# A change to a kernel

A Trainium2 kernel in Tile for eight cores. Each change is traced through the code before it is run; then its result is given, and at the end why.

## The inputs

From the reference program:

~~~python
kernel_name = 'mk_conv_seq_d1_conv_nchw512_372756'
_drawn_inputs = setup_float32
def setup_float32(seed: int = 0):
    np.random.seed(seed)
    _w = jnp.asarray
    def _rec_inputs():
        import jax
        import jax.numpy as jnp
        _gk = jax.random.key(0)
        x = 7.22e-05 + 1 * jax.random.normal(jax.random.fold_in(_gk, 1), (16, 512, 32, 32), jnp.float32)
        return x
    x = _rec_inputs()
    def _L0_conv_setup():
        import jax, jax.numpy as jnp
        import numpy as np
        NUM_GROUPS = 32
        EPS = 1e-06
        NUM_HEADS = 8
        def group_norm32(x, gamma, beta):
            b, c, h, w = x.shape
            xf = x.astype(jnp.float32).reshape(b, NUM_GROUPS, -1)
            mean = xf.mean(axis=-1, keepdims=True)
            var = xf.var(axis=-1, keepdims=True)
            xn = ((xf - mean) * jax.lax.rsqrt(var + EPS)).reshape(b, c, h, w)
            xn = xn * gamma[None, :, None, None] + beta[None, :, None, None]
            return xn.astype(x.dtype)
        key = jax.random.key(0)
        ks = jax.random.split(key, 4)
        b, c, h, w = (16, 512, 32, 32)
        x = jax.random.normal(ks[0], (b, c, h, w), dtype=jnp.float32)
        w_qkv = jax.random.normal(ks[1], (3 * c, c), dtype=jnp.float32) * (1.0 / np.sqrt(c))
        b_qkv = jnp.zeros((3 * c,), dtype=jnp.float32)
        w_proj = jax.random.normal(ks[2], (c, c), dtype=jnp.float32) * (1.0 / np.sqrt(c))
        b_proj = jnp.zeros((c,), dtype=jnp.float32)
        gamma = jnp.ones((c,), dtype=jnp.float32)
        beta = jnp.zeros((c,), dtype=jnp.float32)
        return {'x': x, 'w_qkv': w_qkv, 'b_qkv': b_qkv, 'w_proj': w_proj, 'b_proj': b_proj, 'gamma': gamma, 'beta': beta}
    _L0_conv_all = _L0_conv_setup()
    _L0_conv_in = {k: v for k, v in _L0_conv_all.items() if k in ('w_qkv', 'b_qkv', 'w_proj', 'b_proj', 'gamma', 'beta', )}
    del _L0_conv_all
    return {
        "x": x,
        "L0_conv_w_qkv": _L0_conv_in["w_qkv"],
        "L0_conv_b_qkv": _L0_conv_in["b_qkv"],
        "L0_conv_w_proj": _L0_conv_in["w_proj"],
        "L0_conv_b_proj": _L0_conv_in["b_proj"],
        "L0_conv_gamma": _L0_conv_in["gamma"],
        "L0_conv_beta": _L0_conv_in["beta"],
    }
def setup_float32(seed=0):
    import zlib
    import numpy as np
    out = dict(_drawn_inputs(seed))
    spreads = {'L0_conv_b_qkv': (0.0, 0.1),
     'L0_conv_b_proj': (0.0, 0.1),
     'L0_conv_gamma': (1.0, 0.2),
     'L0_conv_beta': (0.0, 0.1)}
    factors = {}
    for name, (base, spread) in spreads.items():
        noise = np.random.default_rng([zlib.crc32(name.encode()), seed]).standard_normal(out[name].shape)
        drawn = base * np.exp(spread * noise) if base else spread * noise
        out[name] = jnp.asarray(drawn.astype(out[name].dtype))
    for name, factor in factors.items():
        out[name] = (out[name] * factor).astype(out[name].dtype)
    return out
def setup_inputs():
    return {k: jnp.asarray(v).astype(jnp.bfloat16) for k, v in setup_float32(0).items()}
~~~

## The kernel

This version passes the check below.

~~~python
import concourse.bass as bass
import concourse.tile as tile
from concourse import mybir
from concourse.masks import make_identity
from concourse.libnrt import PhysicalAddress
from concourse.kernels.custom_comms.operand import get_peer_info
BF = mybir.dt.bfloat16
F32 = mybir.dt.float32
ACT = mybir.ActivationFunctionType
OP = mybir.AluOpType
ET = mybir.EngineType
L2P = {PhysicalAddress.from_phys(p).to_logical(): PhysicalAddress.from_phys(p) for p in range(128)}
NB = 2
NT = 4
HW = 1024
SCALE = 0.125
EPS = 1e-6
SLICES = {0: [(0, 512), (512, 512)], 1: [(0, 512), (512, 256), (768, 256)]}
def input_shard_spec():
    return {"x": (("core_a", "core_b", "hbm"), None, None, None)}
class Step:
    __slots__ = ("b", "si", "n0", "ns", "pair", "ms", "unit")
class Unit:
    __slots__ = ("b", "si", "n0", "ns", "pair", "steps", "idx", "ptiles")
def build_units():
    units = []
    for b in range(NB):
        combos = []
        for si, (n0, ns) in enumerate(SLICES[b]):
            for pair in range(4):
                combos.append((si, n0, ns, pair))
        for si, n0, ns, pair in combos:
            u = Unit()
            u.b, u.si, u.n0, u.ns, u.pair, u.idx = b, si, n0, ns, pair, len(units)
            u.steps = []
            u.ptiles = {}
            units.append(u)
    steps = []
    for u in units:
        per = 512 // u.ns
        for m0 in range(0, 8, per):
            s = Step()
            s.b, s.si, s.n0, s.ns, s.pair, s.unit = u.b, u.si, u.n0, u.ns, u.pair, u
            s.ms = list(range(m0, m0 + per))
            u.steps.append(len(steps))
            steps.append(s)
    return units, steps
def kernel(tc, ins, outs):
    nc = tc.nc
    out = outs[0]
    x, wqkv, bqkv = ins["x"], ins["L0_conv_w_qkv"], ins["L0_conv_b_qkv"]
    wproj, bproj = ins["L0_conv_w_proj"], ins["L0_conv_b_proj"]
    gamma, beta = ins["L0_conv_gamma"], ins["L0_conv_beta"]
    units, steps = build_units()
    pieces = [(b, si, n0, ns) for b in range(NB) for si, (n0, ns) in enumerate(SLICES[b])]
    land = {}
    for b, si, n0, ns in pieces:
        land[b, si] = nc.dram_tensor(f"land_{b}_{si}", [8, 128, NT * ns], BF)
    from contextlib import ExitStack
    with ExitStack() as st:
        def pool(name, bufs=1, **kw):
            return st.enter_context(tc.tile_pool(name=name, bufs=bufs, **kw))
        const = pool("const")
        psS = pool("psS", 2, space=bass.MemoryType.PSUM)
        psA = pool("psA", 1, space=bass.MemoryType.PSUM)
        psM = pool("psM", 2, space=bass.MemoryType.PSUM)
        ppool = pool("ppool", 20)
        work = pool("work", 2)
        opool = pool("opool", 3)
        xs = [const.tile([128, NT, HW], BF, name=f"x{b}") for b in range(NB)]
        xn = [const.tile([128, NT, HW], BF, name=f"xn{b}") for b in range(NB)]
        wT = const.tile([128, NT, 1536], BF, name="wT")
        wpT = const.tile([128, NT, 512], BF, name="wpT")
        qk = [[const.tile([128, 2, HW], BF, name=f"qk{b}_{p}") for p in range(4)] for b in range(NB)]
        vv = [[const.tile([128, 8, 65], BF, name=f"v{b}_{m}") for m in range(8)] for b in range(NB)]
        ident = const.tile([128, 128], BF, name="ident")
        gmat = const.tile([128, 128], F32, name="gmat")
        par = const.tile([24, 128], BF, name="par")
        parT = const.tile([128, 24], F32, name="parT")
        bvb = const.tile([128, 512], BF, name="bvb")
        rzall = const.tile([128, 128], F32, name="rzall")
        def xsrc(b, t):
            return x[b, t * 128:(t + 1) * 128].rearrange("p h w -> p (h w)")
        for t in range(NT):
            nc.sync.dma_start(out=xs[0][:, t], in_=xsrc(0, t))
        nc.gpsimd.dma_start(out=par[0:4], in_=gamma.rearrange("(t p) -> t p", p=128))
        nc.gpsimd.dma_start(out=par[4:8], in_=beta.rearrange("(t p) -> t p", p=128))
        nc.gpsimd.dma_start(out=par[8:12], in_=bproj.rearrange("(t p) -> t p", p=128))
        nc.gpsimd.dma_start(out=par[12:24], in_=bqkv.rearrange("(t p) -> t p", p=128))
        for k in range(NT):
            nc.sync.dma_start(out=wT[:, k, 0:1024], in_=wqkv[0:1024, k * 128:(k + 1) * 128], transpose=True)
        for k in range(NT):
            nc.sync.dma_start(out=wT[:, k, 1024:1536], in_=wqkv[1024:1536, k * 128:(k + 1) * 128], transpose=True)
        for k in range(NT):
            nc.sync.dma_start(out=wpT[:, k, :], in_=wproj[:, k * 128:(k + 1) * 128], transpose=True)
        nc.sync.dma_start(out=bvb[:], in_=bqkv[1024:1536].rearrange("(a n) -> a n", a=1).to_broadcast([128, 512]))
        nc.sync.dma_start(out=xs[1][:], in_=x[1].rearrange("(t p) h w -> p t (h w)", p=128))
        st.enter_context(tc.manual_schedule(engines={ET.PE, ET.DVE, ET.Activation, ET.Pool}))
        make_identity(nc, ident[:])
        nc.gpsimd.memset(gmat[:], 1.0 / 16)
        nc.gpsimd.affine_select(out=gmat[:].rearrange("p (g j) -> p g j", j=16), in_=gmat[:].rearrange("p (g j) -> p g j", j=16),
                                pattern=[[-16, 8], [0, 16]], compare_op=OP.is_ge, fill=0.0, base=0, channel_multiplier=1)
        nc.gpsimd.affine_select(out=gmat[:].rearrange("p (g j) -> p g j", j=16), in_=gmat[:].rearrange("p (g j) -> p g j", j=16),
                                pattern=[[16, 8], [0, 16]], compare_op=OP.is_ge, fill=0.0, base=15, channel_multiplier=-1)
        for b in range(NB):
            for m in range(8):
                nc.gpsimd.memset(vv[b][m][:, :, 64:65], 1.0)
        def mm_tile(shape, dtype, name):
            return psM.tile(shape, dtype, name=name, tag="mm")
        ptp = mm_tile([128, 24], BF, "ptp")
        nc.tensor.transpose(ptp[:], par[:], ident[0:24, 0:24])
        nc.vector.tensor_copy(parT[:], ptp[:])
        gT, bT, bpT, bqT = parT[:, 0:4], parT[:, 4:8], parT[:, 8:12], parT[:, 12:24]
        ab = [None, None]
        st2s = [const.tile([128, NT, 2], F32, name=f"st2_{b}") for b in range(NB)]
        abt = [const.tile([128, 2, NT], F32, name=f"ab{b}") for b in range(NB)]
        def stat_tile(b, t):
            def go():
                if b == 0 and t == 1:
                    junk = work.tile([128, HW], BF, name="junk")
                    nc.scalar.activation(junk[:], xs[b][:, t], ACT.Identity, scale=1.0 / HW, accum_out=st2s[b][:, t, 0:1])
                    nc.scalar.activation(junk[:], xs[b][:, t], ACT.Square, scale=1.0 / 32, accum_out=st2s[b][:, t, 1:2])
                    return
                bs = work.tile([128, 2, 6], F32, name="bs")
                for h in range(2):
                    nc.vector.bn_stats(bs[:, h], xs[b][:, t, h * 512:(h + 1) * 512])
                nc.vector.bn_aggr(st2s[b][:, t], bs[:].rearrange("p a f -> p (a f)"))
                mt = st2s[b][:, t, 0:1]
                nc.vector.scalar_tensor_tensor(st2s[b][:, t, 1:2], mt, mt, st2s[b][:, t, 1:2], op0=OP.mult, op1=OP.add)
            return go
        def stat_fin(b):
            st2 = st2s[b]
            gp = mm_tile([128, NT, 2], F32, "gp")
            nc.tensor.matmul(gp[:].rearrange("p t k -> p (t k)"), gmat[:], st2[:].rearrange("p t k -> p (t k)"), start=True, stop=True)
            gs = work.tile([128, NT, 2], F32, name="gs")
            nc.vector.tensor_copy(gs[:], gp[:])
            var = work.tile([128, NT], F32, name="var")
            nc.vector.tensor_tensor(var[:], gs[:, :, 0], gs[:, :, 0], op=OP.mult)
            nc.vector.tensor_tensor(var[:], gs[:, :, 1], var[:], op=OP.subtract)
            nc.vector.tensor_scalar(var[:], var[:], 0.0, EPS, op0=OP.max, op1=OP.add)
            rstd = work.tile([128, NT], F32, name="rstd")
            ri = rstd[:].bitcast(mybir.dt.int32)
            nc.vector.tensor_scalar(ri, var[:].bitcast(mybir.dt.int32), 1, None, op0=OP.logical_shift_right)
            nc.vector.tensor_scalar(ri, ri, -1, 0x5F3759DF, op0=OP.mult, op1=OP.add)
            tmp = work.tile([128, NT], F32, name="tmp")
            for _ in range(3):
                nc.vector.tensor_tensor(tmp[:], rstd[:], rstd[:], op=OP.mult)
                nc.vector.scalar_tensor_tensor(tmp[:], tmp[:], -0.5, var[:], op0=OP.mult, op1=OP.mult)
                nc.vector.scalar_tensor_tensor(rstd[:], tmp[:], 1.5, rstd[:], op0=OP.add, op1=OP.mult)
            a, bb = abt[b][:, 0], abt[b][:, 1]
            nc.vector.tensor_tensor(a, rstd[:], gT, op=OP.mult)
            nc.vector.tensor_tensor(bb, gs[:, :, 0], a, op=OP.mult)
            nc.vector.tensor_tensor(bb, bT, bb, op=OP.subtract)
        def xnorm(b, t):
            a, bb = abt[b][:, 0], abt[b][:, 1]
            if b == 0 and t == 1:
                nc.scalar.activation(xn[b][:, t], xs[b][:, t], ACT.Identity, bias=bb[:, t:t + 1], scale=a[:, t:t + 1])
            elif b == 0:
                nc.vector.tensor_scalar(xn[b][:, t], xs[b][:, t], a[:, t:t + 1], bb[:, t:t + 1], op0=OP.mult, op1=OP.add)
            else:
                nc.gpsimd.tensor_scalar(xn[b][:, t], xs[b][:, t], a[:, t:t + 1], bb[:, t:t + 1], op0=OP.mult, op1=OP.add)
        for t in range(NT):
            stat_tile(0, t)()
        stat_fin(0)
        for t in (0, 2, 3, 1):
            xnorm(0, t)
        KORD = (0, 2, 3, 1)
        def f_qk(b, pair, which, half):
            def go():
                ps = mm_tile([128, 512], F32, "qkps")
                ot = which * 4 + pair
                for k in KORD:
                    nc.tensor.matmul(ps[:], wT[:, k, ot * 128:(ot + 1) * 128], xn[b][:, k, half * 512:(half + 1) * 512],
                                     start=(k == KORD[0]), stop=(k == KORD[-1]))
                nc.vector.tensor_scalar(qk[b][pair][:, which, half * 512:(half + 1) * 512], ps[:], bqT[:, ot:ot + 1], None, op0=OP.add)
            return go
        def f_v(b, m):
            def go():
                ps = mm_tile([128, 512], F32, "vps")
                for k in range(NT):
                    nc.tensor.matmul(ps[:], xn[b][:, k, m * 128:(m + 1) * 128], wT[:, k, 1024:1536],
                                     start=(k == 0), stop=(k == NT - 1))
                nc.vector.tensor_tensor(vv[b][m][:, :, 0:64], ps[:].rearrange("p (h d) -> p h d", d=64),
                                        bvb[:].rearrange("p (h d) -> p h d", d=64), op=OP.add)
            return go
        o_tiles = {}
        oT_tiles = {}
        avs = {}
        zoff = [0]
        def f_av(u, e, j):
            nt = u.ns // 128
            def go():
                if j == 0:
                    avs[u.idx, e] = psA.tile([128, 2, 512], F32, name="av", tag="av")
                av = avs[u.idx, e]
                for m in range(8):
                    pt, off = u.ptiles[m]
                    for r in range(2):
                        nc.tensor.matmul(av[:, r, j * 65:(j + 1) * 65], pt[64 * r:64 * r + 64, e, off + j * 128: off + (j + 1) * 128],
                                         vv[u.b][m][64 * r:64 * r + 64, u.pair * 2 + e, :], start=(m == 0), stop=(m == 7))
                if j == nt - 1:
                    z0 = zoff[0]
                    zoff[0] += nt
                    rz = rzall[:, z0:z0 + nt]
                    os = work.tile([128, nt, 65], F32, name="os", tag="os")
                    osf = os[:].rearrange("p n d -> p (n d)")
                    nc.vector.tensor_copy(osf, av[:, 0, 0:nt * 65])
                    nc.vector.tensor_tensor(osf, osf, av[:, 1, 0:nt * 65], op=OP.add)
                    nc.vector.reciprocal(rz, os[:, :, 64])
                    if e == 0:
                        o_tiles[u.idx] = opool.tile([128, nt, 128], BF, name="o", tag="o")
                    nc.vector.tensor_tensor(o_tiles[u.idx][:, :, e * 64:(e + 1) * 64], os[:, :, 0:64],
                                            rz.rearrange("p (n a) -> p n a", a=1).to_broadcast([128, nt, 64]), op=OP.mult)
            return go
        def f_tr(u):
            nt = u.ns // 128
            def go():
                key = (u.b, u.si)
                if key not in oT_tiles:
                    oT_tiles[key] = opool.tile([128, 4, u.ns], BF, name=f"oT{u.ns}", tag="oT")
                tp = mm_tile([128, u.ns], BF, "trps")
                for j in range(nt):
                    nc.tensor.transpose(tp[:, j * 128:(j + 1) * 128], o_tiles[u.idx][:, j], ident[:])
                nc.vector.tensor_copy(oT_tiles[key][:, u.pair], tp[:])
            return go
        y_tiles = {}
        def f_proj(b, si, n0, ns, ct):
            def go():
                key = (b, si)
                if ct == 0:
                    y_tiles[key] = opool.tile([128, NT, ns], BF, name=f"y{ns}", tag="y")
                ps = mm_tile([128, ns], F32, "pjps")
                for k in range(NT):
                    nc.tensor.matmul(ps[:], wpT[:, k, ct * 128:(ct + 1) * 128], oT_tiles[key][:, k], start=(k == 0), stop=(k == NT - 1))
                nc.vector.scalar_tensor_tensor(y_tiles[key][:, ct], ps[:], bpT[:, ct:ct + 1], xs[b][:, ct, n0:n0 + ns], op0=OP.add, op1=OP.add)
                if ct == NT - 1:
                    send(b, si, n0, ns)
            return go
        piece_no = {(b, si): i for i, (b, si, _, _) in enumerate(pieces)}
        cc = st.enter_context(tc.collective(replica_groups=[list(range(8))], shared_outs=[l[:] for l in land.values()], sems=len(pieces)))
        first = [True]
        def send(b, si, n0, ns):
            recv = cc.sems[piece_no[b, si]]
            y = y_tiles[b, si]
            ld = land[b, si]
            for arm in tc.SwitchCoreId(engines=[ET.Pool, ET.SP], n=128):
                r = arm.logical % 8
                base = arm.logical - r
                if r != 0:
                    pi = get_peer_info(arm.pa, L2P[base])
                    cc.remote_dma(ld[r], y[:].rearrange("p t n -> p (t n)"), remote_sem=recv, pid=pi.peer_pid,
                                  routing_id=pi.peer_routing_id, dma_engine_mask=pi.peer_dma_mask)
                else:
                    if first[0]:
                        cc.wait_entry_barrier(synchronizes=[])
                    tot = sum(bin(get_peer_info(L2P[base + q], arm.pa).peer_dma_mask).count("1") for q in range(1, 8))
                    nc.sync.dma_start(out=out[b].rearrange("(t p) h w -> p t (h w)", p=128)[:, :, n0:n0 + ns], in_=y[:])
                    cc.wait_inc(recv, tot, acquire=[ld[:]])
                    for q in range(1, 8):
                        nc.sync.dma_start(out=out[q * 2 + b].rearrange("(t p) h w -> p t (h w)", p=128)[:, :, n0:n0 + ns],
                                          in_=ld[q].rearrange("p (t n) -> p t n", t=NT))
            first[0] = False
        MM = 0.263
        fill = []
        avq = []
        other = {}
        nsteps = len(steps)
        first_unit = {}
        for u in units:
            first_unit.setdefault((u.b, u.pair), u.steps[0])
        bstart = {0: 0, 1: min(u.steps[0] for u in units if u.b == 1)}
        def add(rel, dl, cost, fn):
            fill.append([rel, dl, len(fill), cost, fn])
        B1REL = 32
        for b in range(NB):
            for pair in range(4):
                if b == 0 and pair == 0:
                    continue
                dl = first_unit[b, pair] - 2
                for half in range(2):
                    for which in (1, 0):
                        late = 8 if (b == 0 and half == 1 and which == 0) else 0
                        add(0 if b == 0 else B1REL, dl + late - (0 if late else 3 - (half * 2 + 1 - which)), 4 * MM, f_qk(b, pair, which, half))
            for m in range(8):
                add(0 if b == 0 else B1REL, bstart[b] + 7 - (7 - m), 4 * MM, f_v(b, m))
        lastu = {}
        for u in units:
            lastu[u.b, u.si] = u
            end = u.steps[-1] + 1
            nt = u.ns // 128
            n = len(u.steps)
            for e in range(2):
                for j in range(nt):
                    avq.append((end, n, len(avq), u, f_av(u, e, j), e == 1 and j == nt - 1))
        for t in range(NT):
            other.setdefault(12 + 3 * t, []).append(stat_tile(1, t))
        other.setdefault(25, []).append(lambda: stat_fin(1))
        for t in range(NT):
            other.setdefault(26, []).append(lambda t=t: xnorm(1, t))
        S = {}
        def emit_qk(s):
            stp = steps[s]
            t = psS.tile([128, 2, 512], F32, name="s", tag="s")
            S[s] = t
            for i, m in enumerate(stp.ms):
                for e in range(2):
                    q = qk[stp.b][stp.pair]
                    nc.tensor.matmul(t[:, e, i * stp.ns:(i + 1) * stp.ns], q[64 * e:64 * e + 64, 1, m * 128:(m + 1) * 128],
                                     q[64 * e:64 * e + 64, 0, stp.n0:stp.n0 + stp.ns], start=True, stop=True)
        def emit_exp(s):
            stp = steps[s]
            p = ppool.tile([128, 2, 512], BF, name="p", tag="p")
            nc.scalar.activation(p[:], S[s][:], ACT.Exp, scale=SCALE)
            for i, m in enumerate(stp.ms):
                stp.unit.ptiles[m] = (p, i * stp.ns)
        def emit_av(s):
            k = 0
            while avq and avq[0][0] <= s and (k == 0 or (k == 1 and s - avq[0][2] > avq[0][1]) or s >= nsteps):
                _, n, i, u, fn, last = avq.pop(0)
                fn()
                k += 1
                if last:
                    add(s + 1, s + 2, u.ns // 128 * 0.066, f_tr(u))
                    if lastu[u.b, u.si] is u:
                        for ct in range(4):
                            add(s + 2, s + 5 + 2 * ct, 4 * MM * u.ns / 512, f_proj(u.b, u.si, u.n0, u.ns, ct))
        total = sum(f[3] for f in fill) + 16.8 + 4.2
        pace = total / nsteps * 1.01
        GROUP = 2 * 4 * MM
        for half in range(2):
            for which in (1, 0):
                f_qk(0, 0, which, half)()
        emit_qk(0)
        acc = 0.0
        for s in range(nsteps):
            if s + 1 < nsteps:
                emit_qk(s + 1)
            emit_exp(s)
            emit_av(s)
            for fn in other.pop(s, []):
                fn()
            go = acc + GROUP * 0.99 <= pace * (s + 1)
            goal = pace * (s + 1)
            while True:
                avail = [f for f in fill if f[0] <= s]
                if not avail:
                    break
                f = min(avail, key=lambda f: (f[1], f[2]))
                if f[1] > s and (not go or acc >= goal):
                    break
                go = True
                fill.remove(f)
                f[4]()
                acc += f[3]
        emit_av(nsteps)
        for f in sorted(fill, key=lambda f: (f[1], f[2])):
            f[4]()
~~~

## The check

Each version is built for the chip and then run in the instruction-level simulator with its race detector on. The run must end, and the outputs must be finite and agree with the reference within bounds. A version can fail by a data race, a semaphore race, a deadlock, NaN or inf, wrong values, a read of memory that it has not written, or a refusal by the build. The simulator fills memory that was never written with NaN and refuses most reads of bytes that still belong to an earlier tile. Tile gives a tile its slot at its first write; tiles of one tag take their slots in the order in which the code first writes them, while other ready work may be reordered; a deadlock over slots is found when the kernel is built.

## Change 1, to the kernel above

~~~diff
--- before.py
+++ after.py
@@ -15,7 +15,7 @@
 HW = 1024
 SCALE = 0.125
 EPS = 1e-6
-SLICES = {0: [(0, 512), (512, 512)], 1: [(0, 512), (512, 256), (768, 256)]}
+SLICES = {0: [(0, 512), (512, 512)], 1: [(0, 512), (512, 256), (768, 128), (896, 128)]}
 def input_shard_spec():
     return {"x": (("core_a", "core_b", "hbm"), None, None, None)}
 class Step:
@@ -64,7 +64,7 @@
         psS = pool("psS", 2, space=bass.MemoryType.PSUM)
         psA = pool("psA", 1, space=bass.MemoryType.PSUM)
         psM = pool("psM", 2, space=bass.MemoryType.PSUM)
-        ppool = pool("ppool", 20)
+        ppool = pool("ppool", 34)
         work = pool("work", 2)
         opool = pool("opool", 3)
         xs = [const.tile([128, NT, HW], BF, name=f"x{b}") for b in range(NB)]
@@ -187,30 +187,33 @@
         oT_tiles = {}
         avs = {}
         zoff = [0]
+        avbank = psA.tile([128, 2, 512], F32, name="avbank")
+        slot = [0]
         def f_av(u, e, j):
             nt = u.ns // 128
-            def go():
-                if j == 0:
-                    avs[u.idx, e] = psA.tile([128, 2, 512], F32, name="av", tag="av")
-                av = avs[u.idx, e]
+            grp = min(2, nt)
+            def go():
+                jj = j % grp
+                av = avbank[:, :, slot[0] * 130:(slot[0] + 1) * 130]
                 for m in range(8):
                     pt, off = u.ptiles[m]
                     for r in range(2):
-                        nc.tensor.matmul(av[:, r, j * 65:(j + 1) * 65], pt[64 * r:64 * r + 64, e, off + j * 128: off + (j + 1) * 128],
+                        nc.tensor.matmul(av[:, r, jj * 65:(jj + 1) * 65], pt[64 * r:64 * r + 64, e, off + j * 128: off + (j + 1) * 128],
                                          vv[u.b][m][64 * r:64 * r + 64, u.pair * 2 + e, :], start=(m == 0), stop=(m == 7))
-                if j == nt - 1:
+                if jj == grp - 1:
+                    slot[0] = (slot[0] + 1) % 3
                     z0 = zoff[0]
-                    zoff[0] += nt
-                    rz = rzall[:, z0:z0 + nt]
-                    os = work.tile([128, nt, 65], F32, name="os", tag="os")
+                    zoff[0] += grp
+                    rz = rzall[:, z0:z0 + grp]
+                    os = work.tile([128, grp, 65], F32, name="os", tag="os")
                     osf = os[:].rearrange("p n d -> p (n d)")
-                    nc.vector.tensor_copy(osf, av[:, 0, 0:nt * 65])
-                    nc.vector.tensor_tensor(osf, osf, av[:, 1, 0:nt * 65], op=OP.add)
+                    nc.vector.tensor_copy(osf, av[:, 0, 0:grp * 65])
+                    nc.vector.tensor_tensor(osf, osf, av[:, 1, 0:grp * 65], op=OP.add)
                     nc.vector.reciprocal(rz, os[:, :, 64])
-                    if e == 0:
+                    if u.idx not in o_tiles:
                         o_tiles[u.idx] = opool.tile([128, nt, 128], BF, name="o", tag="o")
-                    nc.vector.tensor_tensor(o_tiles[u.idx][:, :, e * 64:(e + 1) * 64], os[:, :, 0:64],
-                                            rz.rearrange("p (n a) -> p n a", a=1).to_broadcast([128, nt, 64]), op=OP.mult)
+                    nc.vector.tensor_tensor(o_tiles[u.idx][:, j + 1 - grp:j + 1, e * 64:(e + 1) * 64], os[:, :, 0:64],
+                                            rz.rearrange("p (n a) -> p n a", a=1).to_broadcast([128, grp, 64]), op=OP.mult)
             return go
         def f_tr(u):
             nt = u.ns // 128
@@ -269,9 +272,15 @@
         for u in units:
             first_unit.setdefault((u.b, u.pair), u.steps[0])
         bstart = {0: 0, 1: min(u.steps[0] for u in units if u.b == 1)}
+        vdone = [0, 0]
         def add(rel, dl, cost, fn):
             fill.append([rel, dl, len(fill), cost, fn])
-        B1REL = 32
+        def v_item(b, m):
+            def go():
+                f_v(b, m)()
+                vdone[b] += 1
+            return go
+        B1REL = 30
         for b in range(NB):
             for pair in range(4):
                 if b == 0 and pair == 0:
@@ -282,7 +291,7 @@
                         late = 8 if (b == 0 and half == 1 and which == 0) else 0
                         add(0 if b == 0 else B1REL, dl + late - (0 if late else 3 - (half * 2 + 1 - which)), 4 * MM, f_qk(b, pair, which, half))
             for m in range(8):
-                add(0 if b == 0 else B1REL, bstart[b] + 7 - (7 - m), 4 * MM, f_v(b, m))
+                add(0 if b == 0 else B1REL, bstart[b] + 10 + m, 4 * MM, v_item(b, m))
         lastu = {}
         for u in units:
             lastu[u.b, u.si] = u
@@ -291,12 +300,13 @@
             n = len(u.steps)
             for e in range(2):
                 for j in range(nt):
-                    avq.append((end, n, len(avq), u, f_av(u, e, j), e == 1 and j == nt - 1))
+                    i = len(avq)
+                    avq.append((end, i + max(n, min(24, int((nsteps - i) * 0.5))), u, f_av(u, e, j), e == 1 and j == nt - 1))
         for t in range(NT):
             other.setdefault(12 + 3 * t, []).append(stat_tile(1, t))
-        other.setdefault(25, []).append(lambda: stat_fin(1))
+        other.setdefault(24, []).append(lambda: stat_fin(1))
         for t in range(NT):
-            other.setdefault(26, []).append(lambda t=t: xnorm(1, t))
+            other.setdefault(25, []).append(lambda t=t: xnorm(1, t))
         S = {}
         def emit_qk(s):
             stp = steps[s]
@@ -313,45 +323,60 @@
             nc.scalar.activation(p[:], S[s][:], ACT.Exp, scale=SCALE)
             for i, m in enumerate(stp.ms):
                 stp.unit.ptiles[m] = (p, i * stp.ns)
+        PAV, PQK, SW = 0.27, 0.27, 0.22
+        future = [16 * 4 * MM * 1.0 + 4.3]
         def emit_av(s):
-            k = 0
-            while avq and avq[0][0] <= s and (k == 0 or (k == 1 and s - avq[0][2] > avq[0][1]) or s >= nsteps):
-                _, n, i, u, fn, last = avq.pop(0)
-                fn()
-                k += 1
-                if last:
-                    add(s + 1, s + 2, u.ns // 128 * 0.066, f_tr(u))
-                    if lastu[u.b, u.si] is u:
-                        for ct in range(4):
-                            add(s + 2, s + 5 + 2 * ct, 4 * MM * u.ns / 512, f_proj(u.b, u.si, u.n0, u.ns, ct))
-        total = sum(f[3] for f in fill) + 16.8 + 4.2
-        pace = total / nsteps * 1.01
-        GROUP = 2 * 4 * MM
+            _, _, u, fn, last = avq.pop(0)
+            fn()
+            if last:
+                c = u.ns // 128 * 0.066
+                future[0] -= c
+                add(s, s + 3, c, f_tr(u))
+                if lastu[u.b, u.si] is u:
+                    for ct in range(4):
+                        c = 4 * MM * u.ns / 512
+                        future[0] -= c
+                        add(s + 2, s + 5 + 2 * ct * u.ns // 512, c, f_proj(u.b, u.si, u.n0, u.ns, ct))
+        def avail_av(s):
+            return avq and avq[0][0] <= s and vdone[avq[0][2].b] == 8
         for half in range(2):
             for which in (1, 0):
                 f_qk(0, 0, which, half)()
         emit_qk(0)
-        acc = 0.0
+        budget = 0.0
         for s in range(nsteps):
             if s + 1 < nsteps:
                 emit_qk(s + 1)
             emit_exp(s)
-            emit_av(s)
+            left = nsteps - s
+            rem = left * PQK + len(avq) * PAV + sum(f[3] for f in fill) * 1.1 + max(0.0, future[0]) * 1.1
+            budget += rem / left - PQK
             for fn in other.pop(s, []):
                 fn()
-            go = acc + GROUP * 0.99 <= pace * (s + 1)
-            goal = pace * (s + 1)
+            nav = 0
+            grouped = False
             while True:
-                avail = [f for f in fill if f[0] <= s]
-                if not avail:
+                cand = [f for f in fill if f[0] <= s]
+                f = min(cand, key=lambda f: (f[1], f[2])) if cand else None
+                a = avq[0] if avail_av(s) and nav < 2 else None
+                if a is not None and (f is None or a[1] < f[1] or (nav == 0 and not grouped and f[1] > s)):
+                    if a[1] > s and budget < PAV / 2:
+                        break
+                    emit_av(s)
+                    nav += 1
+                    budget -= PAV
+                elif f is not None:
+                    if f[1] > s and budget < (f[3] * 2 if not grouped else f[3]) * 0.6:
+                        break
+                    if not grouped:
+                        budget -= SW
+                    grouped = True
+                    fill.remove(f)
+                    f[4]()
+                    budget -= f[3]
+                else:
                     break
-                f = min(avail, key=lambda f: (f[1], f[2]))
-                if f[1] > s and (not go or acc >= goal):
-                    break
-                go = True
-                fill.remove(f)
-                f[4]()
-                acc += f[3]
-        emit_av(nsteps)
+        while avq:
+            emit_av(nsteps)
         for f in sorted(fill, key=lambda f: (f[1], f[2])):
             f[4]()
~~~

### Trace

1. The hunks, in order.
 - `SLICES[1]`: the last 256 columns become two pieces of 128, so six pieces, six `land` tensors and `sems=6`.
 - `ppool`: 20 to 34 slots of 2 KiB.
 - `f_av`: the tag `av` gives way to one tile `avbank` (psA, two banks) with a rotating 130-column slot; evacuation runs per group of `grp` j's; `os`, `rz` and `o` indices change.
 - `v_item`/`vdone`, `B1REL` 30, and later `f_v` deadlines.
 - `avq` tuples carry an absolute deadline; batch 1 statistics move a step earlier.
 - The scheduler: a budget, `nav < 2` per step, and a final `while avq` ahead of the leftover `fill`.

2. Step counts. Batch 0: 8 units of 8 steps, 64. Batch 1: 4·8 + 4·4 + 4·2 + 4·2 = 64. So `nsteps` stays 128. `avq` entries: 64 + 32 + 16 + 8 + 8 = 128, so entry index i and step number stay close. `zoff` grows by `grp` per group and totals 128, exactly the width of `rzall`.

3. Width 128: `per` is 4, `ms` holds four blocks, and `t[:, e, i*128:...]` with i 0..3 fills all 512 columns. `p` offsets are 0, 128, 256, 384. The Exp reads only written columns. `start=True` on each of these matmuls clears bits in a bank, but nothing accumulates there.

4. PSUM space: psS 2×2 banks, `avbank` 2, psM 2, total 8. The slots end at 390 columns, inside 512. The slices `av[:, r, jj*65:(jj+1)*65]` stay in bank r.

5. Does a later group's `start=True` spoil an earlier sum? The Trainium skill's PSUM page says first_mm clears written-bits over the whole bank and written quadrants, not data. Each `go()` runs all m 0..7 for its j before the next j begins, and r=0 and r=1 sit in different banks. No sum is open when another clears its bits. The two row tiles (partitions 0–63 and 64–127) also never share a bank.

6. VectorE may read slot 0 while TensorE would write slot 1 of the same bank. The PSUM page makes this a collision. Both accesses belong to the one tensor `avbank`, and Tile serializes same-bank pairs of two engines within a tensor. The intended overlap may be lost, but nothing is unordered.

7. Evacuation indices. For nt=4, j=1 writes `o[:, 0:2]` and j=3 writes `o[:, 2:4]`. For nt=1, grp=1 and j=0 writes `0:1`. `slot[0]` advances only at a group's end, and `avq` is FIFO, so jj=0 and jj=1 share a slot. All 128 columns of each `o` row are written by e=0 and e=1 before `f_tr`, which the `last` flag adds.

8. SBUF in bytes per partition: xs 16384, xn 16384, wT 12288, wpT 4096, qk 32768, vv 16640, small constants about 2800, so about 101360. ppool 34·2048 = 69632. work about 2·2700 = 5400. opool 3·(1024+4096+4096) = 27648. The sum is about 204040 against about 212992 usable; some 8.9 kB remain, enough for small padding.

9. Are `vv` and `qk` written before they are read in code order? `avail_av` demands `vdone[b] == 8`, and `v_item` counts after `f_v`. Batch 0 values are due by step 17, batch 1 by 64+17 = 81. `stat_fin(1)` at 24 and `xnorm` at 25 precede `B1REL` 30. `f_qk` deadlines are unchanged, for example 6 or less for pair 1's first-half pieces, ahead of `emit_qk(8)` at s=7. Can an overdue item be skipped by a `break`? The a-branch breaks only with `a[1] > s` and either `a[1] < f[1]` or `f[1] > s`, so f is not overdue. The f-branch breaks only with `f[1] > s`. Overdue fill is always emitted.

10. Deadlock over `p`. Entry i is due at i + 24 at most. For unit u of batch 0, the last entry 8u+7 is due at 8u+31. The slot of step 8u is wanted again at `emit_exp(8u+34)`. Three steps remain. From i=80 the deadlines come at most two a step (80 and 81 both at 104, 112 and 113 both at 120), which is within the `nav < 2` limit, and availability (unit 16 ends at 114) comes no later. No entry becomes late.

11. Deadlock over `o`, three slots, with units of only two entries. `f_tr(u)` is due at s_u+3, and `o(u+3)` is first written by the fifth entry after u's last. With two per step that could happen at s_u+2 before `f_tr(u)`. Such a schedule needs last(u) first in step s_u and a second entry in each of steps s_u, s_u+1, s_u+2. A second entry needs `a[1] < f[1] <= s_u+3`. So the fifth entry's deadline would have to be at most s_u+2. Deadlines: 113 gives 120 and 118 gives 123; 115 gives 121 and 120 gives 124; 119 gives 123 and 124 gives 126; 121 gives 124 and 126 gives 128. Each fifth entry is due three later, so the case requires last(u) to be already late, which step 10 excludes. At s_u+3, `f[1] > s` is false, so the "one entry first" clause is off, and `a[1] < f[1]` is false on the tie; `f_tr(u)` goes first.

12. The tail: `while avq` runs with no fill between entries. Entry 124 is due at 126 and 125 at 127, with unit 22 available at 126, so only 126 and 127 (unit 23, end 128) are left. Before its `o`, `f_tr(20)` is due at 124+3 = 127 at the latest and is forced in the last loop step. Units 21, 22, 23 may be live: exactly three slots. The leftover `fill` then runs sorted: `f_tr` for 22 at most 130, for 23 at 131, projections of the last piece from 133.

13. Projection order. Deadlines are s+5 plus `2*ct*128//512` = 0, 0, 1, 1. Equal deadlines are split by `len(fill)`, which rises over four consecutive adds, so ct=0 makes `y` first and ct=3 sends last. Each needed `f_tr` is due at s+3 or before. `oT` and `y` of piece k+3 begin long after piece k's last projection; the sixth piece reuses the slot of (1,0).

14. Communication. `piece_no` gives each piece its own semaphore, so two pieces' counts cannot mix. `ld` is [8, 128, 512] for the new pieces, and the source view is 128×512. Output ranges 768:896 and 896:1024 are disjoint. The runs are 256 bytes; the DMA page says transfers below 512 bytes use read-modify-write, but the Trainium skill does not say that disjoint neighbours lose bytes by it. The internals of `tc.collective`, and any limit on `sems`, are not printed.

15. Weighing: no step followed a fault through. The riskiest places are the three `o` slots with two-entry units and the final drain, closed by the deadline arithmetic and the `a[1] < f[1]` comparison, and the sharing of a bank by `avbank` slots, closed by tracking within one tensor. A residual risk lies in unseen limits on six semaphores. The forecast is a pass.

Verdict before the run: it passes the check (chance of passing: 83 in 100).

### Result

The version passed the check.

## Why change 1 passed

A near version deadlocked:

~~~text
concourse.bass_interp.DeadlockException: Deadlock detected!
Tile p_3029 (needed by I-3030, InstActivation from kernel.py::323) is waiting for a slot of tag 'p' (without tag= or offset=, a tile's tag is its name) of pool 'ppool' (bufs=34); all of that tag's slots are held by p_2120, p_2141, p_2173, p_2194, p_2232, p_2253, p_2280, p_2307, p_2333, p_2360, p_2386, p_2413, p_2439, p_2456, p_2467, p_2490, p_2501, p_2519, p_2530, p_2541, p_2552, p_2569, p_2580, p_2854, p_2859, p_2864, p_2869, p_2874, p_2879, p_2900, p_2927, p_2950, p_2978, p_3001.
[cut]
~~~

From that version to this one:

~~~diff
--- before.py
+++ after.py
@@ -302,5 +302,5 @@
                 for j in range(nt):
                     i = len(avq)
-                    avq.append((end, i + max(n, min(28, int((nsteps - i) * 0.5))), u, f_av(u, e, j), e == 1 and j == nt - 1))
+                    avq.append((end, i + max(n, min(24, int((nsteps - i) * 0.5))), u, f_av(u, e, j), e == 1 and j == nt - 1))
         for t in range(NT):
             other.setdefault(12 + 3 * t, []).append(stat_tile(1, t))
~~~

The tightest place is the 34 `p` slots. Every entry of a unit reads `u.ptiles[m]` for all eight `m`, so the tiles of unit u, for u from 0 to 9 (eight steps each), stay held until its last entry, 8u+7.

The new `p` tile of step 8u+34 reuses the slot of step 8u. If entry 8u+7 comes too late, `emit_exp(8u+34)` waits for it. `psS` has two slots, so `emit_qk(8u+36)`, issued at the top of step 8u+35, waits for that Exp. On the tensor queue it stands ahead of any entry emitted in step 8u+35. Entry 8u+7 must therefore be emitted by step 8u+34.

With `min(24, ...)` it is due at 8u+31, and an overdue entry is emitted, up to two a step. With `min(28, ...)` the cap holds up to i=72, and the due step is 8u+35, one too late.

The near version's message shows the first half: an activation needs `p_3029`, all 34 slots are held. The lines shown do not name the tensor instructions; the second half of the cycle is likely. The only differing line is that cap. The rule comes from the code (in-order queues under `manual_schedule`, slot counts) and the message. The build found the near version's cycle, so it gives no program.

On a chip. No chip run of this version is shown, and a pass in the simulator leaves that open.

The trace in hindsight. The forecast was right. Step 10 decided it: due at 8u+31, slot wanted at 8u+34, deadlines at most two a step from i=80.

Step 11 has one false count: "Each fifth entry is due three later". For 121 and 126 the due steps are 124 and 128, four later; its conclusion stands, since a wider gap only helps.

Step 13's "begin long after" is unproved: by deadlines, piece (1,0) can be projected as late as step 122, and unit 20 is available at 122. Deadline order, not distance, keeps those safe.

Step 14 rested on left-out internals of `tc.collective`. The pass settles, for the simulator, its doubts about six semaphores and 256-byte runs.

To carry over. When a scheduler's deadline for consumers changes beside a fixed slot count, compute for the last reader of each tile its latest emission step, and compare it with the step at which the slot's next writer blocks the in-order queue ahead of that reader.
